# A change to a kernel

A Trainium2 kernel in raw Bass. Each change is traced through the code before it is run; then its result is given, and at the end why.

## The inputs

From the reference program:

~~~python
kernel_name = 'mk_gps_d2_gnn_r16_dc8b11'
~~~

The reference program's inputs, by name, type and shape:

~~~text
x: float32 [6250, 256]
src: int32 [106250]
dst: int32 [106250]
edge_attr_4: float32 [106250, 4]
edge_attr_8: float32 [106250, 8]
node_vec1: float32 [6250, 1]
L0_gnn_W: float32 [256, 256]
L0_gnn_att_src: float32 [4, 64]
L0_gnn_att_dst: float32 [4, 64]
L0_gnn_bias: float32 [256]
L0_mix_w_qkv: float32 [256, 768]
L0_mix_b_qkv: float32 [768]
L0_mix_kln_g: float32 [32]
L0_mix_kln_b: float32 [32]
L0_mix_vln_g: float32 [32]
L0_mix_vln_b: float32 [32]
L0_mix_w1: float32 [256, 256]
L0_mix_b1: float32 [256]
L0_mix_w2: float32 [256, 256]
L0_mix_b2: float32 [256]
L0_ffn_Wr: float32 [256, 8]
L0_ffn_br: float32 [8]
L0_ffn_W1: float32 [8, 256, 512]
L0_ffn_b1: float32 [8, 512]
L0_ffn_W2: float32 [8, 512, 256]
L0_ffn_b2: float32 [8, 256]
L0_ffn_gamma: float32 [256]
L0_ffn_beta: float32 [256]
L1_gnn_sc_w0: float32 [64, 64]
L1_gnn_sc_w1: float32 [64, 64]
L1_gnn_lin1_w0: float32 [64, 64]
L1_gnn_lin1_w1: float32 [64, 64]
L1_gnn_fc_w1: float32 [8, 64]
L1_gnn_fc_w2: float32 [64, 256]
L1_gnn_lin2_w00: float32 [64, 64]
L1_gnn_lin2_w01: float32 [64, 64]
L1_gnn_lin2_w10: float32 [64, 64]
L1_gnn_lin2_w11: float32 [64, 64]
L1_mix_Wqkv: float32 [1536, 256]
L1_mix_Wout: float32 [256, 512]
L1_mix_bout: float32 [256]
L1_ffn_attention_mask: float32 [8, 1, 1, 256]
L1_ffn_wr: float32 [256, 1]
L1_ffn_br: float32 [1]
L1_ffn_w1: float32 [256, 1024]
L1_ffn_b1: float32 [1024]
L1_ffn_w2: float32 [1024, 256]
L1_ffn_b2: float32 [256]
~~~

## The kernel

This version passes the check below. Parts that the changes do not touch are left out, as marked.

~~~python
from contextlib import ExitStack, contextmanager
import concourse.bass as bass
from concourse import mybir
F32 = mybir.dt.float32
I32 = mybir.dt.int32
BF16 = mybir.dt.bfloat16
U32 = mybir.dt.uint32
U16 = mybir.dt.uint16
ALU = mybir.AluOpType
ACT = mybir.ActivationFunctionType
AX = mybir.AxisListType
N = 6250
C = 256
# ... lines 14 to 18 left out
P = 128
# ... lines 20 to 27 left out
W = 64
NPAD = N + W
NB = 2
# ... lines 31 to 107 left out
def ln_apply(nc, v, xn, x, mv, rn, tiles=2):
# ... lines 109 to 114 left out
def front0(env, acc, den, iota, adst_all):
    nc, a, sem, ident, ones, stats = (env[k] for k in ("nc", "a", "sem", "ident", "ones", "stats"))
# ... lines 117 to 120 left out
    with ExitStack() as ctx:
        sb = lambda n, s, d=F32: ctx.enter_context(nc.sbuf_tensor("f0_" + n, s, d))
        pb = lambda n, s: ctx.enter_context(nc.psum_tensor("f0_" + n, s, F32))
# ... lines 124 to 142 left out
        zpad = sb("zpad", [W, 3 * H0], BF16)
        pT, pH, pX, pR = pb("pT", [128, 2, 512]), pb("pH", [128, 2, 512]), pb("pX", [P, NB, 512]), pb("pR", [P, 512])
# ... lines 145 to 153 left out
        with nc.Block() as block:
# ... lines 155 to 201 left out
            def _(pool):
                nc.gpsimd.memset(mhalf[:, :], -0.5)
                nc.gpsimd.memset(zpad[:, :], 0.0).then_inc(s_zp, 1)
                nc.gpsimd.iota(iotaI[:, :], pattern=[[1, W]], base=0, channel_multiplier=0)
# ... lines 206 to 226 left out
            def _(v):
# ... lines 228 to 239 left out
                def floats():
# ... lines 241 to 252 left out
                    for i in range(2):
                        for b in range(NB):
                            last = nc.vector.tensor_scalar(gdiag[:, i, b, :], ident[0:QB, 0:QB], gm[:, b, i:i + 1], None, ALU.mult)
# ... lines 256 to 284 left out
                def split(t0, n, stored):
                    if stored is not None:
# ... lines 287 to 324 left out
            def _(act):
# ... lines 326 to 337 left out
                def turn(u, s, lo):
# ... lines 339 to 341 left out
                    nc.scalar.copy(xnT[:, s, :, :], pT[:, s % 2, 0:2 * CH].rearrange("p (k n) -> p k n", k=2))\
# ... lines 343 to 363 left out
            def _(pe):
                def transposes(u, s, lo):
# ... lines 366 to 368 left out
                    for k in range(2):
                        for t in range(2):
                            last = nc.tensor.transpose(pT[:, s, k * CH + t * R:k * CH + t * R + R],
                                                       xn[:, s, t, 128 * k:128 * k + 128], ident[0:R, 0:R])
# ... lines 373 to 382 left out
                def indices(i):
# ... lines 384 to 386 left out
                    for b in range(NB):
                        for j in range(GT):
                            last = nc.tensor.transpose(pX[:, b, QB * j:QB * (j + 1)],
                                                       stf[:, i, b, :].rearrange("q (p j) -> q p j", j=GT)[:, :, j],
                                                       ident[0:QB, 0:QB])
# ... lines 392 to 431 left out
def one_hots(nc, env, iota, out, g):
    return nc.vector.tensor_tensor(
        out=out, in0=iota.unsqueeze(1).broadcast_to([P, GT, W]),
        in1=env["dstRel"][:, bass.ds(g * GT, GT)].unsqueeze(2).broadcast_to([P, GT, W]), op=ALU.is_equal)
# ... lines 436 to 438 left out
def edges0(env, acc, den, pI, adst_all):
    nc, a, sem, ident, ones = (env[k] for k in ("nc", "a", "sem", "ident", "ones"))
# ... lines 441 to 445 left out
    with ExitStack() as ctx:
        sb = lambda n, s, d=F32: ctx.enter_context(nc.sbuf_tensor("e0_" + n, s, d))
        pb = lambda n, s: ctx.enter_context(nc.psum_tensor("e0_" + n, s, F32))
        ix = sb("ix", [P, SLOTS, GT], I32)
        rows = sb("rows", [P, SLOTS, GT, TAB0])
        dw = sb("dw", [W, SLOTS, 3 * H0], BF16)
        oh = sb("oh", [P, SLOTS, GT, W])
        ohT = sb("ohT", [W, 2, GT, P], BF16)
# ... lines 454 to 456 left out
        ohp = sb("ohp", [P, 3, GT, H0, W])
        wkv = env["wkv0"][:, :].rearrange("p (k n) -> p k n", k=3)
# ... lines 459 to 463 left out
        pT = pb("pT", [128, 1024])
        pE = pb("pE", [P, 512])
        pU = pb("pU", [128, 2, 512])
        pKV, pS = pb("pKV", [128, 512]), pb("pS", [128, 512])
        iota = pI[:, 0:W]
        eq = pI[:, W:W + GT * W].rearrange("p (j n) -> p j n", n=W)
        s_gat = env["s_rows"]
        s_dw = [sem(f"e0_dw{i}") for i in range(SLOTS)]
        s_ix, s_oh, s_T, s_ohT, s_E, s_lg, s_ed, s_p, s_ohp, s_acc, s_add = (
# ... lines 473 to 501 left out
        def one_pass():
            with nc.Block() as block:
# ... lines 504 to 518 left out
                def _(sp):
# ... lines 520 to 556 left out
                    def next_stages():
                        w2, crow = env["b0_w2"], env["b0_crow"]
                        sp.dma_start(w2[:, :, :], a["L0_mix_w2"].rearrange("(k p) n -> p k n", p=128)).then_inc(s_ew, 16)
# ... lines 560 to 592 left out
                    def step(g, s, lo, hi, k):
# ... lines 594 to 598 left out
                        sp.dma_start(dw[:, s, :], env["dst_tab"][bass.ds(base, W), :]).then_inc(s_dw[s], 16)
                        ahead(lo, hi)
                        if k is not None and s == 0:
# ... lines 602 to 605 left out
                def _(act):
# ... lines 607 to 610 left out
                    def turn(g, s, lo):
# ... lines 612 to 614 left out
                        nc.scalar.copy(ohT[:, s % 2, :, :],
                                       pT[0:W, 0:P * GT].rearrange("p (j e) -> p j e", e=P))\
                          .then_inc(s_ohT, 1)
# ... lines 618 to 626 left out
                    def step(g, s, lo, hi, k):
# ... lines 628 to 642 left out
                        if k is not None and s in (1, 4):
                            hold(act, s_kv, 2 * k + 1 + s // 4)
                            nc.scalar.activation(sq[:, :], pKV[0:R, :], ACT.Square).then_inc(s_sq, 1)
                        if k is not None and s in (2, 5):
# ... lines 647 to 652 left out
                def _(v):
# ... lines 654 to 678 left out
                    def centered():
# ... lines 680 to 682 left out
                        nc.vector.scalar_tensor_tensor(out=centre[:, :], in0=env["mask1"][:, :], scalar=-1.0 / 64,
                                                       in1=ident[:, :], op0=ALU.mult, op1=ALU.add)
                        v.wait_ge(s_qw, 32)
                        for s in (1, 2):
                            src = wqkv[:, :, :].rearrange("p k (h s d) -> p k h s d", s=3, d=HD)[:, :, :, s, :]
                            dst = wkv[:, :, (s - 1) * C:s * C].rearrange("p k (h d) -> p k h d", d=HD)
# ... lines 689 to 701 left out
                    def add(g, s):
                        base = v.value_load(baseI[0:1, bass.ds(g, 1)], min_val=0, max_val=N)
                        v.wait_ge(s_acc, g + 1)
                        for q in range(2):
                            w = acc[D0 * q:D0 * (q + 1), :, bass.ds(base, W)]
                            part = pU[D0 * q:D0 * (q + 1), s % 2, 0:4 * W].rearrange("p (k h n) -> p k h n", k=2, h=2)
                            nc.vector.tensor_tensor(out=w, in0=w, in1=part[:, :, q, :], op=ALU.add)
                        w = den[:, bass.ds(base, W)]
                        nc.vector.tensor_tensor(out=w, in0=w, in1=pU[0:H0, s % 2, 4 * W:5 * W], op=ALU.add).then_inc(s_add, 1)
# ... lines 711 to 732 left out
                    def weighted(g, s, lo):
                        v.wait_ge(s_p, g + 1)
                        v.wait_ge(s_eq, g + 1)
                        nc.vector.tensor_tensor(
                            out=ohp[:, s % 3, :, :, :], in0=eq.unsqueeze(2).broadcast_to([P, GT, H0, W]),
                            in1=p[:, s % 3, :, 0:H0].unsqueeze(3).broadcast_to([P, GT, H0, W]), op=ALU.mult)\
# ... lines 739 to 746 left out
                    def fold_rows():
                        v.wait_ge(s_f["qt"], 1)
                        nc.vector.tensor_copy(wqT[:, :, :], pKV[:, :].rearrange("p (g n) -> p g n", g=2)).then_inc(s_f["qtc"], 1)
# ... lines 750 to 752 left out
                        for g in range(2):
                            last = nc.vector.tensor_scalar(kdiag[:, g, :], ident[:, :], ksum[:, g:g + 1], None, ALU.mult)
                        last.then_inc(s_f["kd"], 1)
                    def fold_columns():
                        v.wait_ge(s_f["d"], 1)
                        nc.vector.tensor_copy(dcol[:, :, :], pKV[:, 0:C].rearrange("p (g n) -> p g n", g=2)).then_inc(s_f["dc"], 1)
# ... lines 759 to 780 left out
                    def fold_mixed():
                        v.wait_ge(s_f["m"], 1)
                        nc.vector.tensor_copy(m1[:, :, :], pKV[:, :].rearrange("p (g n) -> p g n", g=2)).then_inc(s_f["mc"], 1)
                    def fold_out():
                        v.wait_ge(s_f["g"], 1)
                        nc.vector.tensor_tensor(out=g0[:, :, :], in0=pKV[:, :].rearrange("p (k n) -> p k n", k=2), in1=w1[:, :, :],
                                                op=ALU.add).then_inc(s_f["gc"], 1)
                        nc.vector.tensor_tensor(out=g0b[:, :], in0=pS[:, 300:302], in1=b1c[:, :], op=ALU.add)
                    def step(g, s, lo, hi, k):
# ... lines 790 to 798 left out
                            fold_queries()
                        if hi <= GROUPS - 3:
                            hots(g + 2, (s + 2) % SLOTS, lo + 2)
                        if lo >= 1:
                            if lo >= 2:
                                v.wait_ge(s_ohp, g - 1)
                            one_hots(nc, env, iota, eq, g - 1).then_inc(s_eq, 1)
                        exponents(g, s, lo)
                        if lo >= 3:
                            add(g - 3, s + 1)
                        if lo >= 1:
                            weighted(g - 1, (s - 1) % SLOTS, lo - 1)
                        if k is not None and s in (1, 4):
                            v.wait_ge(s_sq, 2 * k - 1 + s // 4)
                            nc.vector.tensor_reduce(ss[:, s // 4, :], sq[:, :].rearrange("p (g d) -> p g d", d=HD), AX.X,
                                                    ALU.add).then_inc(s_ss, 1)
                        if k is not None and s in (2, 5):
                            t = s // 5
                            v.wait_ge(s_sd, 2 * k - 1 + t)
                            nc.vector.reciprocal(ri[:, t, :], sd[:, t, :])
                            v.drain()
                            v.wait_ge(s_ks, 2 * k - 1 + t)
                            nc.vector.tensor_tensor(
                                out=kvn[:, t, :, 0:128].rearrange("p q (h d) -> p q h d", d=HD),
                                in0=pKV[0:R, :].rearrange("p (q h d) -> p q h d", q=4, d=HD),
                                in1=ri[:, t, :].rearrange("p (q h) -> p q h", q=4).unsqueeze(3).broadcast_to([R, 4, 4, HD]),
                                op=ALU.mult).then_inc(s_kvn, 1)
                        if lo == LATE:
                            fold_rows()
                        if lo == LATE + 1:
                            fold_columns()
                        if lo == LATE + 4:
                            fold_mixed()
                        if lo == LATE + 5:
                            fold_out()
                        if lo == hi and lo in KEYS:
                            n = KEYS.index(lo)
                            v.wait_ge(s_t1, n + 1)
                            if n >= 2:
                                v.wait_ge(s_td1[n % 2], 16 * (n // 2))
                            nc.vector.tensor_copy(turned1[:, n % 2, :], pKV[:, :]).then_inc(s_tc1, 1)
                            if n < 2:
                                fold_affine(n)
                        if lo == GROUPS - 1:
                            v.wait_ge(s_ohp, g)
                            one_hots(nc, env, iota, eq, g).then_inc(s_eq, 1)
                            weighted(g, s, lo)
                            for i in (2, 1, 0):
                                v.drain()
                                add(g - i, s + i)
                            v.drain()
# ... lines 850 to 855 stand in the diff
                        hold(pe, s_oh, g + 1)
                        for j in range(GT):
                            last = nc.tensor.transpose(pT[0:W, P * j:P * (j + 1)], oh[:, s, j, :], ident[:, :])
                        last.then_inc(s_T, 1)
                    def logits(g, s, lo):
                        pe.wait_ge(s_ohT, g + 1)
                        pe.wait_ge(s_dw[s], (g // SLOTS + 1) * 16)
                        if lo >= 1:
                            pe.wait_ge(s_lg, g)
                        for j in range(GT):
                            last = nc.tensor.matmul(pE[:, 3 * H0 * j:3 * H0 * j + 3 * H0], ohT[:, s % 2, j, :], dw[:, s, :],
                                                    start=True, stop=True)
                        last.then_inc(s_E, 1)
                    def sums(g, s, lo):
                        pe.wait_ge(s_ohp, g + 1)
                        if lo >= 2:
                            pe.wait_ge(s_add, g - 1)
                        for j in range(GT):
                            for k in range(2):
                                nc.tensor.matmul(pU[:, s % 2, 2 * W * k:2 * W * (k + 1)], rows[:, s, j, 128 * k:128 * k + 128],
                                                 ohp[:, s % 3, j, 2 * k:2 * k + 2, :], start=j + k == 0, stop=j == GT - 1,
                                                 skip_group_check=True)
                        for j in range(GT):
                            last = nc.tensor.matmul(pU[0:D0, s % 2, 4 * W:5 * W], p[:, s % 3, j, :], oh[:, s, j, :],
                                                    start=False, stop=j == GT - 1, skip_group_check=True)
                        last.then_inc(s_acc, 1)
                    def products(t):
                        nc.tensor.matmul(pKV[0:R, :], ones[0:1, 0:R], wkv[0:1, 2, :], start=True, stop=False)
                        for i in range(2):
                            last = nc.tensor.matmul(pKV[0:R, :], xk[:, i, t * R:t * R + R], wkv[:, i, :], start=False,
                                                    stop=i == 1)
                        last.then_inc(s_kv, 1)
                    def key_weights(n):
                        if n == 0:
                            pe.wait_ge(s_kw, 32)
                            pe.wait_ge(s_f["dc"], 1)
                        elif n == 2:
                            pe.wait_ge(s_f["gc"], 1)
                        else:
                            pe.wait_ge(s_tc1, n)
                        if n == 4:
                            pe.wait_ge(s_wo, 16)
                        for i in range(4):
                            to = pKV[:, 128 * i:128 * i + 128]
                            if n < 4:
                                for h in range(2):
                                    last = nc.tensor.matmul(to[64 * h:64 * h + 64, :],
                                                            component_columns(wk1[:, n // 2, C * i:C * i + C], n % 2, h),
                                                            centre[:, :], start=True, stop=True)
                            else:
                                f = 512 * (i % 2) + 128 * (2 * (n - 4) + i // 2)
                                last = nc.tensor.transpose(to, wk1[:, 0, f:f + 128], ident[:, :])
# ... lines 908 to 915 left out
                                                    start=False, stop=False, skip_group_check=True)
                        last.then_inc(s_ks, 1)
                    def fold(n):
                        pg = pKV[:, :].rearrange("p (g n) -> p g n", g=2)
                        if n == 0:
                            pe.wait_ge(s_f["wq"], 1)
                            for g in range(2):
                                for k in range(2):
                                    last = nc.tensor.transpose(pg[:, g, 128 * k:128 * k + 128],
                                                               wq[:, k, 128 * g:128 * g + 128], ident[:, :])
                            last.then_inc(s_f["qt"], 1)
                        if n == 1:
                            pe.wait_ge(s_f["qtc"], 1)
                            pe.wait_ge(s_f["kd"], 1)
                            for g in range(2):
                                last = nc.tensor.matmul(pKV[:, 128 * g:128 * g + 128], ones[:, :], kdiag[:, g, :], start=True,
                                                        stop=True)
                            last.then_inc(s_f["d"], 1)
                        if n == 4:
                            pe.wait_ge(s_f["kvT"], 2)
                            pe.wait_ge(s_tc1, 2)
                            pe.wait_ge(s_fw, 16 * 20)
                            for g in range(2):
                                last = nc.tensor.matmul(pg[:, g, :], kvT[:, g, :], w1[:, g, :], start=True, stop=True)
                            last.then_inc(s_f["m"], 1)
                        if n == 5:
                            pe.wait_ge(s_f["mc"], 1)
                            for k in range(2):
                                for g in range(2):
                                    nc.tensor.matmul(pg[:, k, :], wqT[:, g, 128 * k:128 * k + 128], m1[:, g, :],
                                                     start=g == 0, stop=g == 1)
                            for f in range(2):
                                for g in range(2):
                                    last = nc.tensor.matmul(pS[:, 300 + f:301 + f], m1[:, g, 128 * f:128 * f + 128], bqc[:, g:g + 1],
                                                            start=g == 0, stop=g == 1)
                            last.then_inc(s_f["g"], 1)
                    def step(g, s, lo, hi, k):
                        if lo == 0:
                            nc.tensor.matmul(pS[:, 0:260], env["zeros"][0:1, :],
                                             env["zeros"][0:1, 0:65].unsqueeze(1).broadcast_to([1, 4, 65]), start=True,
                                             stop=False, skip_group_check=True).then_inc(s_kv, 1)
                            nc.tensor.matmul(pKV[:, :], env["zeros"][0:1, :],
                                             env["zeros"][0:1, :].unsqueeze(1).broadcast_to([1, 4, 128]), start=True,
                                             stop=True).then_inc(s_kv, 1)
                            pe.wait_ge(s_am, 1)
                            nc.tensor.transpose(pE[0:H0, 0:R], amax[:, :], ident[0:R, 0:R]).then_inc(s_amT, 1)
                            turn(0, 0, 0)
                            pe.wait_ge(s_am1, 1)
                            nc.tensor.transpose(pE[0:1, 128:128 + H0], am1[:, :], ident[0:H0, 0:H0]).then_inc(s_amr, 1)
                            pe.wait_ge(s_amrc, 1)
                            nc.tensor.matmul(pE[:, 256:256 + H0], ones[0:1, :], amr[:, :], start=True, stop=True)\
                              .then_inc(s_amb, 1)
# ... lines 968 to 973 stand in the diff
                            sums(g - 2, (s - 2) % SLOTS, lo - 2)
                        if hi <= GROUPS - 2:
                            logits(g + 1, (s + 1) % SLOTS, lo + 1)
                        if lo == SLOTS and s == 0:
                            pe.wait_ge(s_wq, 1)
                        if k is not None and s == 0:
                            gram(k, 1, 0)
                            pe.wait_ge(s_xk, 16 * k)
                            products(0)
                        if k is not None and s == 3:
                            gram(k, 0, 1)
                            products(1)
                        if lo == LATE:
                            gram(CHUNKS + 1, 1, 0)
                        if LATE <= lo <= LATE + 5:
                            fold(lo - LATE)
                        if lo == hi and lo in KEYS:
                            key_weights(KEYS.index(lo))
                        if lo == GROUPS - 1:
                            sums(g - 1, (s - 1) % SLOTS, lo - 1)
                            sums(g, s, lo)
                    blocks(pe, step)
        window_loop(env, iota, one_pass, s_gat,
                    s_dw + [s_ix, s_oh, s_eq, s_T, s_ohT, s_E, s_lg, s_ed, s_p, s_ohp, s_acc, s_add,
                            s_xk, s_kv, s_sq, s_ss, s_sd, s_kvn, s_ks, s_qw, s_wq,
                            s_am, s_amT, s_am1, s_amr, s_amrc, s_amb, s_gb,
                            s_blank, s_zd, s_ew, s_kw, s_wo, s_t1, s_tc1, s_ld, s_fw] + s_td1 + list(s_f.values()),
                    W, GROUPS, GT, GROUPS)
def row_bc(ap, parts):
    return ap.rearrange("(o n) -> o n", o=1).broadcast_to([parts, ap.shape[0]])
def first_inputs(env):
    a, b = env["wk1"], env["wkv0"]
    return [tuple(t[0:n, i:i + 2 * w].rearrange("p (t c) -> p t c", t=2) for t, n, i, w in (
        (a, R, C * 2 * s, C), ((a, b)[s], R, 4 * C * (1 - s), TAB0), ((a, b)[s], 128, (4 * C) * (1 - s) + 2 * TAB0, CH)))
        for s in range(2)]
def back0(env, acc, den):
    nc, a, sem, ident, ones, stats = (env[k] for k in ("nc", "a", "sem", "ident", "ones", "stats"))
    cv = env["chunk_view"]
    g0, g0b, pself = env["g0"], env["g0b"], env["pself"]
    x_v, tab_v, x1_v = cv(env["x_in"]), cv(env["tab0"]), cv(env["x_d"][0])
    with ExitStack() as ctx:
        sb = lambda n, s, d=F32: ctx.enter_context(nc.sbuf_tensor("b0_" + n, s, d))
        pb = lambda n, s: ctx.enter_context(nc.psum_tensor("b0_" + n, s, F32))
        w2, crow = env["b0_w2"], env["b0_crow"]
        inputs_of = first_inputs(env) + [(sb(f"xt{i}", [R, 2, C]), sb(f"ht{i}", [R, 2, TAB0]), sb(f"xnT{i}", [128, 2, CH]))
                                         for i in (2, 3)]
        xt, ht, xnT = zip(*inputs_of)
        us = sb("us", [128, 2, 2, CH])
        ds_ = sb("ds", [H0, 2, CH])
        warm = sb("warm", [1, 1])
        gT = sb("gT", [128, 2, 2, CH])
# ... lines 1025 to 1035 left out
        pU, pH, pO, pT = (pb("pU", [R, 2, 512]), pb("pH", [128, 2, 512]), pb("pO", [R, 2, 512]), pb("pT", [128, 512]))
# ... lines 1037 to 1050 left out
        with nc.Block() as block:
# ... lines 1052 to 1082 left out
            def _(act):
# ... lines 1084 to 1116 left out
                def turn(u, s, lo):
# ... lines 1118 to 1121 left out
                    for k in range(2):
                        last = nc.scalar.activation(xT[:, s, k, :], pT[:, k * CH:k * CH + CH], ACT.Copy,
# ... lines 1124 to 1157 left out
            def _(v):
# ... lines 1159 to 1172 left out
                def step(u, q, lo, hi):
                    s = q % 2
                    if lo == 0:
# ... lines 1176 to 1190 left out
                        nc.vector.tensor_scalar(crow[:, 3, :], cpart[:, 0, :], ident[0:3, 0:1], None, ALU.mult)
                        v.drain()
                        nc.vector.scalar_tensor_tensor(out=crow[:, 0, :], in0=cpart[:, 1, :], scalar=ident[0:3, 1:2],
                                                       in1=crow[:, 3, :], op0=ALU.mult, op1=ALU.add)
                        v.drain()
                        for t in range(2):
                            nc.vector.scalar_tensor_tensor(out=crow3[:, t, :], in0=cpart[:, 2, :], scalar=ident[0:3, 2:3],
# ... lines 1198 to 1244 left out
            def _(pe):
                def front(u, q, s, lo):
# ... lines 1247 to 1249 left out
                    for t in range(2):
                        for k in range(2):
                            nc.tensor.transpose(pU[:, s, t * C + 128 * k:t * C + 128 * k + 128],
                                                us[:, s, k, t * R:t * R + R], ident[:, :])
# ... lines 1254 to 1256 left out
                    for t in range(2):
                        n = 2 * CH + t * H0
                        last = nc.tensor.transpose(pH[0:R, s, n:n + H0], ds_[:, s, t * R:t * R + R], ident[0:H0, 0:H0])
# ... lines 1260 to 1266 left out
                def turn(u, s, lo):
# ... lines 1268 to 1270 left out
                    for k in range(2):
                        for t in range(2):
                            last = nc.tensor.transpose(pT[:, k * CH + t * R:k * CH + t * R + R],
                                                       xn1[:, s, t, 128 * k:128 * k + 128], ident[0:R, 0:R])
                    last.then_inc(s_T, 1)
                def step(u, r, lo, hi):
# ... lines 1277 to 1288 left out
                    for t in range(2):
                        for f in range(2):
                            last = nc.tensor.matmul(pO[:, s, t * C:(t + 1) * C], gT[:, s, f, t * R:t * R + R], w2[:, f, :],
# ... lines 1292 to 1298 left out
def ffn0(env, z):
    nc, a, sem, ident, ones, stats = (env[k] for k in ("nc", "a", "sem", "ident", "ones", "stats"))
    cv = env["chunk_view"]
    x1_v, x2_v = cv(env["x_d"][0]), cv(env["x_d"][1])
    NF = 2 * F0 // 128
    with ExitStack() as ctx:
        sb = lambda n, s, d=F32: ctx.enter_context(nc.sbuf_tensor("m_" + n, s, d))
        pb = lambda n, s: ctx.enter_context(nc.psum_tensor("m_" + n, s, F32))
        w1 = sb("w1", [128, 2, 2, F0])
        w2 = sb("w2", [128, NF, C])
# ... lines 1309 to 1327 left out
        pH, pO, pT = pb("pH", [128, NF // 2, 512]), pb("pO", [R, 512]), pb("pT", [128, 512])
        st = z[0:QB1, 2, 0:2 * NB * GE1].bitcast(I32).rearrange("q (i b e) -> q i b e", i=2, b=NB)
        gm = sb("gm", [QB1, 2, NB, SUB])
        at = [0]
# ... lines 1332 to 1360 left out
        with nc.Block() as block:
            @block.sync
            def _(sp):
# ... lines 1364 to 1381 left out
                def experts():
# ... lines 1383 to 1390 left out
                    for j, e in enumerate(es):
                        sp.dma_start(w2[:, j * NF // 2:(j + 1) * NF // 2, :],
# ... lines 1393 to 1447 left out
            def _(act):
# ... lines 1449 to 1461 left out
                def turn(u, s, lo):
# ... lines 1463 to 1466 left out
                    nc.scalar.copy(xT[:, s, :, :], pT[:, 0:2 * CH].rearrange("p (k n) -> p k n", k=2)).then_inc(s_xT, 1)
# ... lines 1468 to 1508 left out
            def _(v):
# ... lines 1510 to 1587 left out
                nc.vector.tensor_copy(wB[:, :], pT[:, 0:2])
                v.drain()
                v.wait_ge(s_w2, 64)
                for j in range(2):
                    w = w2[:, j * NF // 2:(j + 1) * NF // 2, :]
# ... lines 1593 to 1657 left out
            def _(pe):
# ... lines 1659 to 1662 left out
                nc.tensor.matmul(pT[:, 0:2], ones[0:1, :], sm[0:1, 6:8], start=True, stop=True).then_inc(s_l, 1)
                def indices(i):
# ... lines 1665 to 1667 left out
                    for b in range(NB):
                        view = stf[:, i, b, :].rearrange("q (s p j) -> q s j p", s=SUB, j=ST)
                        for t in range(T1):
                            last = nc.tensor.transpose(pX[:, b, QB1 * t:QB1 * (t + 1)], view[:, t // ST, t % ST, :],
                                                       ident[0:QB1, 0:QB1])
                    if i == 0:
                        pe.wait_ge(s_lin, 96)
                        for t in range(2):
                            last = nc.tensor.transpose(pAt[:, CHUNKS * t:CHUNKS * t + CHUNKS], attr_raw[:, t:CH:2],
                                                       ident[0:CHUNKS, 0:CHUNKS])
# ... lines 1678 to 1692 left out
                def output(u, s, lo):
                    if lo >= 1:
                        pe.wait_ge(s_Or, u)
                    for t in range(2):
                        for f in range(NF):
                            if t == 0 and f % 2 == 0:
                                pe.wait_ge(s_g, NF // 2 * u + f // 2 + 1)
                            last = nc.tensor.matmul(pO[:, t * C:(t + 1) * C], hT[:, s % 2, f, t * R:t * R + R], w2[:, f, :],
                                                    start=f == 0, stop=f == NF - 1)
                    last.then_inc(s_O, 1)
                def turn(u, s, lo):
# ... lines 1704 to 1706 left out
                    for k in range(2):
                        for t in range(2):
                            last = nc.tensor.transpose(pT[:, k * CH + t * R:k * CH + t * R + R],
                                                       xn2[:, s, t, 128 * k:128 * k + 128], ident[0:R, 0:R])
# ... lines 1711 to 1743 left out
def edges1(env, z):
    nc, a, sem, ident = (env[k] for k in ("nc", "a", "sem", "ident"))
    srcI, baseI = env["srcI"], env["baseI"]
    PAIRS = T1 // 2
    QW = SUB * W1
    HID = 512
    with ExitStack() as ctx:
        sb = lambda n, s, d=F32: ctx.enter_context(nc.sbuf_tensor("e1_" + n, s, d))
        pb = lambda n, s: ctx.enter_context(nc.psum_tensor("e1_" + n, s, F32))
# ... lines 1753 to 1757 left out
        w1, w2 = env["e1_w1"], env["e1_w2"]
# ... lines 1759 to 1762 left out
        wkv = sb("wkv", [128, 2, 2 * HID])
# ... lines 1764 to 1769 left out
        pT = pH[0:8 * T1, P * PAIRS:P * (PAIRS + 1)]
        pW, pU, pKV, pS = pb("pW", [P, 4, 512]), pb("pU", [128, 512]), pb("pKV", [128, 512]), pb("pS", [128, 512])
        iota = pW[:, 3, C:C + W1]
        eq = pW[:, 3, C + W1:C + W1 + T1 * W1].rearrange("p (j n) -> p j n", n=W1)
        woT = wkv[:, 0, :].rearrange("p (g c) -> p g c", g=4)
        wq = wkv[:, 1, :].rearrange("p (g c) -> p g c", g=4)
# ... lines 1776 to 1779 left out
        s_ix, s_T, s_esT, s_F, s_h, s_W, s_msg, s_eq, s_oh, s_acc, s_us, s_flip, s_add = (
            sem("e1_" + n) for n in ("ix", "T", "esT", "F", "silu", "W", "msg", "equal", "oh", "acc", "copied", "flip",
                                     "added"))
        s_wk, s_xk, s_kv, s_read, s_ab, s_sd, s_ri, s_vs, s_gram, s_cp = (
# ... lines 1784 to 1792 left out
        def in_chunks(hi):
            return hi < LAST
        def behind_chunk(lo):
            return PER <= lo < LAST + PER
        def one_pass():
            with nc.Block() as block:
# ... lines 1799 to 1813 left out
                def _(sp):
                    def chunk(c):
                        sp.dma_start(xk[:, :, :], env["xnT_d"][2][:, :, bass.ds(c * CH, CH)]).then_inc(s_xk, 16)
                    def step(g, r, lo, hi, c):
# ... lines 1818 to 1824 left out
                        if lo == 1:
                            chunk(0)
                            sp.dma_start(wkv[:, :, :], env["wkv1_d"]).then_inc(s_wk, 16)
                        if in_chunks(hi) and lo >= PER and s == 3:
# ... lines 1829 to 1845 left out
                def _(act):
# ... lines 1847 to 1850 left out
                    def attributes(g, s, lo):
# ... lines 1852 to 1854 left out
                        nc.scalar.copy(esT[:, s % 2, :], pT).then_inc(s_esT, 1)
# ... lines 1856 to 1867 left out
                    def squares(c, n, lo):
# ... lines 1869 to 1872 left out
                        nc.scalar.copy((kc, vc)[b][0:R, t, :], pKV[0:R, :]).then_inc(s_cp, 1)
                        act.wait_ge(s_cp, 4 * c + n + 1)
                        for h in range(8):
                            head = pKV[0:R, 64 * h:64 * h + 64]
                            last = nc.scalar.activation(head, head, ACT.Square, accum_out=(ssk, ssv)[b][:, t, h:h + 1])
                        last.then_inc(s_read, 1)
# ... lines 1879 to 1881 left out
                    def scaled(c, t):
                        hold(act, s_ri, 2 * c + t + 1)
                        hold(act, s_read, 4 * c + 2 * t + 2)
# ... lines 1885 to 1888 left out
                    def step(g, r, lo, hi, c):
# ... lines 1890 to 1898 left out
                        if in_chunks(hi) and q >= 1:
# ... lines 1900 to 1908 left out
                        if in_chunks(hi) and q == 3:
                            root(c, 0)
                        if in_chunks(hi) and q == 4:
                            scaled(c, 0)
                        for n in range(2):
                            if lo == LAST + 7 + 2 * n:
                                act.wait_ge(s_M, n + 1)
                                nc.scalar.copy(kc[:, n, :], pKV[:, :]).then_inc(s_m1, 1)
                        if lo == LAST + 11:
                            act.wait_ge(s_G, 1)
                            nc.scalar.copy(env["g0"][:, :, :], pKV[:, :].rearrange("p (k c) -> p k c", k=2))
# ... lines 1920 to 1924 left out
                def _(v):
# ... lines 1926 to 1935 left out
                    def variances(c, t):
                        v.wait_ge(s_read, 4 * c + 2 * t + 2)
# ... lines 1938 to 1944 left out
                    def step(g, r, lo, hi, c):
# ... lines 1946 to 1982 left out
                        if in_chunks(hi) and q in (2, 4):
                            variances(c, q // 2 - 1)
                        if in_chunks(hi) and q == 3:
# ... lines 1986 to 1989 left out
                            v.wait_ge(s_gram, 2 * CHUNKS)
                            for d in range(4):
                                last = nc.vector.scalar_tensor_tensor(
                                    out=dT[:, d, :], in0=pS[:, 128 * d:128 * d + 128], scalar=64.0 / N,
                                    in1=env["mask1"][:, :], op0=ALU.mult, op1=ALU.mult)
                            last.then_inc(s_dT, 1)
                        if lo == GROUPS1 - 1:
                            bases = [base_of(g, i) for i in range(SUB)]
                            for i in range(SUB):
                                add(g, lo, i, bases[i])
                            v.drain()
                    turns(v, step)
                @block.tensor
                def _(pe):
                    def front(g, s, lo, c):
                        if lo >= 1:
                            pe.wait_ge(s_h, g)
                        hold(pe, s_es[s], (c + 1) * 32)
                        nc.tensor.transpose(pT, es[:, s, :, :].rearrange("p j f -> p (j f)"), ident[:, :])\
                          .then_inc(s_T, 1)
                    def first(g, r):
                        hold(pe, s_esT, g + 1)
                        for i in range(PAIRS):
                            last = nc.tensor.matmul(pH[:, P * i:P * (i + 1)], w1[:, i, :], esT[:, r % 2, :],
                                                    start=True, stop=True)
                        last.then_inc(s_F, 1)
                    def second(g, r, lo, i):
                        if i == 0:
                            pe.wait_ge(s_h, g + 1)
                            if lo >= 1:
                                pe.wait_ge(s_msg, g * PAIRS)
                        elif i == 1:
                            pe.wait_ge(s_oh, g + 1)
                        else:
                            pe.wait_ge(s_msg, g * PAIRS + 1)
                        for n in range(2):
                            last = nc.tensor.matmul(region(i)[:, n, :], hT[64 * n:64 * n + 64, r % 2, i, :],
                                                    w2[64 * n:64 * n + 64, :], start=True, stop=True)
                        last.then_inc(s_W, 1)
                    def sums(g, r, lo):
                        pe.wait_ge(s_msg, (g + 1) * PAIRS)
                        pe.wait_ge(s_oh, g + 1)
                        if lo >= 1:
                            hold(pe, s_add, SUB * g)
                        for j in range(ST):
                            for c in range(4):
                                for i in range(SUB):
                                    m = msg[:, r % 2, ST * i + j, :, :]
                                    u8 = pU[W1 * i:W1 * i + W1, :].rearrange("p (b c) -> p b c", b=8)
                                    last = nc.tensor.matmul(
                                        u8[:, 0:8:2, :] if c == 0 else u8[:, 1:2 + 2 * c:2 * c, :], oh[:, r % 2, ST * i + j, c, :],
# ... lines 2041 to 2046 stand in the diff
                            last = nc.tensor.transpose(pU[:, QW * k:QW * k + QW], us[:, 128 * k:128 * k + 128],
                                                       ident[0:QW, 0:QW])
                        last.then_inc(s_flip, 1)
                    def products(c, n, lo):
                        t, b = n // 2, n % 2
                        if lo == 0:
                            pe.wait_ge(s_wk, 16)
                        if n == 0:
                            pe.wait_ge(s_xk, 16 * (c + 1))
                        if lo >= 1:
                            pe.wait_ge(s_read, 4 * c + n)
                        for k in range(2):
                            last = nc.tensor.matmul(pKV[0:R, :], xk[:, k, t * R:t * R + R], wkv[:, k, HID * b:HID * b + HID],
                                                    start=k == 0, stop=k == 1)
                        last.then_inc(s_kv, 1)
                    def gram(c, t):
                        pe.wait_ge(s_vs, 2 * c + t + 1)
                        for d in range(4):
                            last = nc.tensor.matmul(pS[:, 128 * d:128 * d + 128], vc[0:R, t, 128 * d:128 * d + 128],
                                                    kc[0:R, t, 128 * d:128 * d + 128], start=False, stop=False,
                                                    skip_group_check=True)
                        last.then_inc(s_gram, 1)
                    def fold(n):
                        if n == 0:
                            pe.wait_ge(s_wf, 32)
                            pe.wait_ge(s_dT, 1)
                        else:
                            pe.wait_ge(s_m1, n)
                        for i in range(2):
                            d = 2 * n + i
                            last = nc.tensor.matmul(pKV[:, C * i:C * i + C], dT[:, d, :], woT[:, d, :], start=True, stop=True)
                        last.then_inc(s_M, 1)
                    def folded():
                        pe.wait_ge(s_m1, 2)
                        for k in range(2):
                            for h in range(2):
                                for d in range(4):
                                    last = nc.tensor.matmul(pKV[64 * h:64 * h + 64, C * k:C * k + C],
                                                            component_columns(wq[:, d, :], k, h), m1[:, d, :],
                                                            start=d == 0, stop=d == 3)
                        last.then_inc(s_G, 1)
                    def step(g, r, lo, hi, c):
                        q = r % PER
                        if lo == 0:
                            nc.tensor.matmul(pS[:, :], env["zeros"][0:1, :],
                                             env["zeros"][0:1, :].unsqueeze(1).broadcast_to([1, 4, 128]), start=True, stop=False,
                                             skip_group_check=True)
                            front(0, 0, 0, 0)
                            first(0, 0)
                        second(g, r, lo, 0)
                        if hi <= GROUPS1 - 2:
                            front(g + 1, (q + 1) % PER, lo + 1, c + (1 if q == PER - 1 else 0))
                        if lo >= 1:
                            sums(g - 1, r + 1, lo - 1)
                        second(g, r, lo, 1)
                        if hi <= GROUPS1 - 2:
                            first(g + 1, r + 1)
                        second(g, r, lo, 2)
                        if lo >= 1:
# ... lines 2106 to 2111 stand in the diff
                            if lo == LAST + 6 + 2 * n:
                                fold(n)
                        if lo == LAST + 10:
                            folded()
                        if lo == GROUPS1 - 1:
                            sums(g, r, lo)
                            flip(g)
                            pe.drain()
                    turns(pe, step)
        window_loop(env, env["iotaW"][:, :], one_pass, s_gat,
                    s_es + [s_ix, s_T, s_esT, s_F, s_h, s_W, s_msg, s_eq, s_oh, s_acc, s_us, s_flip, s_add,
                            s_wk, s_xk, s_kv, s_read, s_ab, s_sd, s_ri, s_vs, s_gram, s_cp, s_wf, s_dT, s_M, s_m1, s_G, s_wl],
                    W1, GROUPS1, T1, SLOTS1 * SUB)
def second_inputs(env):
    return [(env[n][0:R, 0:2 * C].rearrange("p (t c) -> p t c", t=2),
             env[n][:, 2 * C:2 * C + 2 * CH].rearrange("p (k n) -> p k n", k=2)) for n in ("keys", "values")]
def back1(env, z):
    nc, a, sem, ident, stats, attr = (env[k] for k in ("nc", "a", "sem", "ident", "stats", "attr"))
    cv = env["chunk_view"]
    x2_v, xn_v, out_v = cv(env["x_d"][1]), cv(env["xn3"]), cv(env["out"])
    wsel = env["wsel"]
    with ExitStack() as ctx:
        sb = lambda n, s, d=F32: ctx.enter_context(nc.sbuf_tensor("b1_" + n, s, d))
        pb = lambda n, s: ctx.enter_context(nc.psum_tensor("b1_" + n, s, F32))
        sc_w, lin2, wr, br = (env["b1_" + n] for n in ("sc", "lin2", "wr", "br"))
        xt, xnT = zip(*second_inputs(env), (sb("xt", [R, 2, C]), sb("xnT", [128, 2, CH])))
        zs = sb("zs", [128, 2, 4, CH])
        ga = sb("ga", [R, 2, 2, C])
        ya = sb("ya", [R, 2, C])
        x3 = sb("x3", [R, 2, 2, C])
        yy = sb("yy", [R, 2, 2, C])
        xn = sb("xn", [R, 2, 2, C])
        pr = sb("pr", [R, 2, C])
        bn, mv, ve, mhalf = sb("bn", [R, 2, 6]), sb("mv", [R, 2, 2]), sb("ve", [R, 2]), sb("mhalf", [R, 2])
        rn = sb("rn", [R, 2, 3, 2])
        pA, pB = pb("pA", [R, 2, 512]), pb("pB", [R, 2, 512])
        s_ld = [sem(f"b1_load{i}") for i in range(3)]
        s_st = [sem("b1_store0"), sem("b1_store1")]
        s_zs, s_A, s_ga, s_x3, s_var, s_rstd, s_rn, s_xn, s_y, s_pr = (
            sem("b1_" + n) for n in ("zs", "A", "gated", "x3", "var", "rstd", "scales", "xn", "y", "weighted"))
        def loaded(eng, u, q, lo):
            if q == 2:
                eng.wait_ge(s_ld[q], (u // 3 + 1) * 48)
            elif lo >= 2:
                eng.wait_ge(s_ld[q], (u // 3) * 48)
        with nc.Block() as block:
            @block.sync
            def _(sp):
                def load(u, s):
                    rows_dma(sp, xt[s][:, :, :], x2_v[u], s_ld[s])
                    sp.dma_start(xnT[s][:, :, :], env["xnT_d"][2][:, :, bass.ds(u * CH, CH)]).then_inc(s_ld[s], 16)
# ... lines 2163 to 2294 left out
def ffn1(env):
    nc, a, sem, ident, ones, wsel = (env[k] for k in ("nc", "a", "sem", "ident", "ones", "wsel"))
    NF = F1 // 128
# ... lines 2298 to 2304 left out
    tiles = lambda u: 1 if u == UNITS - 1 else 2
    with ExitStack() as ctx:
        sb = lambda n, s, d=F32: ctx.enter_context(nc.sbuf_tensor("o_" + n, s, d))
        pb = lambda n, s: ctx.enter_context(nc.psum_tensor("o_" + n, s, F32))
        w1 = sb("w1", [128, 2, F1])
        w2 = sb("w2", [128, NF, C])
        b1 = sb("b1", [128, NF])
        b2 = sb("b2", [R, C])
        onesB, before, beforeB = sb("onesB", [R, R], BF16), sb("before", [R, 2, R]), sb("beforeB", [R, 2, R], BF16)
# ... lines 2314 to 2321 left out
        above, same = sb("above", [R, TILES]), sb("same", [R, TILES])
# ... lines 2323 to 2326 left out
        both = sb("both", [R, 2, TILES], BF16)
# ... lines 2328 to 2350 left out
        pT = pb("pT", [128, 512])
# ... lines 2352 to 2357 left out
        def select(v):
# ... lines 2359 to 2422 left out
            nc.vector.tensor_copy(totb[:, :], pT[0:2 * TILES, 0:1].broadcast_to([2 * TILES, R])).then_inc(s_colb, 1)
# ... lines 2424 to 2465 left out
        with nc.Block() as block:
            @block.sync
            def _(sp):
                sp.dma_start(w1[:, :, :], a["L1_ffn_w1"].rearrange("(k p) f -> p k f", p=128)).then_inc(s_w, 16)
                sp.dma_start(b1[:, :], a["L1_ffn_b1"].rearrange("(f p) -> p f", p=128)).then_inc(s_w, 16)
                sp.dma_start(w2[:, :, :], a["L1_ffn_w2"].rearrange("(f p) n -> p f n", p=128)).then_inc(s_w, 16)
# ... lines 2472 to 2530 left out
            def _(act):
# ... lines 2532 to 2541 left out
                def inputs(u):
# ... lines 2543 to 2546 left out
                    nc.scalar.copy(xnT[:, u % 2, :, 0:n],
                                   pT[:, 0:2 * CH].rearrange("p (k n) -> p k n", k=2)[:, :, 0:n]).then_inc(s_xT, 1)
# ... lines 2549 to 2563 left out
            def _(pe):
# ... lines 2565 to 2571 left out
                nc.tensor.matmul(pT[0:2 * TILES, 0:1], marks, onesB[:, 0:1], start=True, stop=True).then_inc(s_col, 1)
# ... lines 2573 to 2592 left out
                def turn(u):
# ... lines 2594 to 2596 left out
                    for k in range(2):
                        for t in range(tiles(u)):
                            last = nc.tensor.transpose(pT[:, k * CH + t * R:k * CH + t * R + R],
                                                       xg[:, u % 4, t, 128 * k:128 * k + 128], ident[0:R, 0:R])
# ... lines 2601 to 2616 left out
                for u in range(UNITS):
# ... lines 2618 to 2621 left out
                    for t in range(tiles(u)):
                        for f in range(NF):
                            if t == 0 and f % 2 == 0:
                                pe.wait_ge(s_g, NF // 2 * u + f // 2 + 1)
                            last = nc.tensor.matmul(pO[:, u % 2, t * C:(t + 1) * C], hT[:, u % 2, f, t * R:t * R + R],
                                                    w2[:, f, :], start=f == 0, stop=f == NF - 1)
# ... lines 2628 to 2673 left out
def gps_kernel(nc, a, out):
# ... lines 2675 to 2678 left out
    with nc.allow_non_contiguous_dma(reason="bias columns and rows of a strided weight"), ExitStack() as ctx:
        sb = lambda n, s, d=F32: ctx.enter_context(nc.sbuf_tensor(n, s, d))
        env = dict(
# ... lines 2682 to 2691 left out
            ident=sb("ident", [128, 128]), ones=sb("ones", [128, 128]), zeros=sb("zeros", [1, 128]),
# ... lines 2693 to 2701 left out
            iotaI=sb("iota_i", [P, W], I32), iotaW=sb("iota", [P, W]))
        env["s_rows"] = [ctx.enter_context(nc.semaphore(f"edge_rows{i}")) for i in range(SLOTS)]
        ident, ones, zeros = env["ident"], env["ones"], env["zeros"]
        with phase(env):
            s_zero = env["sem"]("const_zeroed")
            with nc.Block() as block:
                @block.gpsimd
                def _(pool):
                    nc.gpsimd.memset(ident[:, :], 0.0).then_inc(s_zero, 1)
# ... lines 2711 to 2713 left out
                    nc.gpsimd.affine_select(out=ident[:, :], in_=ident[:, :], compare_op=ALU.not_equal, fill=1.0,
                                            base=0, pattern=[[-1, 128]], channel_multiplier=1)
                    pool.drain()
        with ExitStack() as first:
            acc = first.enter_context(nc.sbuf_tensor("sum0", [128, 2, NPAD], F32))
            den = first.enter_context(nc.sbuf_tensor("den0", [H0, NPAD], F32))
            env["b0_w2"] = first.enter_context(nc.sbuf_tensor("b0_w2", [128, 2, C], F32))
            env["b0_crow"] = first.enter_context(nc.sbuf_tensor("b0_crow", [3, 4, C], F32))
            env["mask0"] = first.enter_context(nc.sbuf_tensor("head_mask", [128, 128], F32))
            env["wk1"], env["wkv0"] = (first.enter_context(nc.sbuf_tensor(n, [128, w], F32))
                                       for n, w in (("key_weights", 8 * C), ("kv_weights", 6 * C)))
            with phase(env), nc.psum_tensor("window0", [P, 512], F32) as pI, \
                    nc.sbuf_tensor("dst_logits", [R, TILES, 8], F32) as adst_all:
                front0(env, acc, den, pI[:, 0:W], adst_all)
# ... lines 2728 to 2762 left out
~~~

## The check

Each version is built for the chip and then run in the instruction-level simulator with its race detector on. The run must end, and the outputs must be finite and agree with the reference within bounds. A version can fail by a data race, a semaphore race, a deadlock, NaN or inf, wrong values, a read of memory that it has not written, or a refusal by the build. The simulator fills memory that was never written with NaN and refuses most reads of bytes that still belong to an earlier tile. The race detector takes semaphore waits and drains, with what follows from them, as order. Queue order serves between TensorE's matmuls and transposes, except in the row-tile case below; on another engine it does not order a compute instruction's write after an earlier compute instruction's read, whatever the distance. It also counts as data races, when nothing orders them, two engines on one PSUM bank and 32-partition quadrant, reads included; two matmuls from different row tiles of one tiling mode into one bank and quadrant; and two Pool instructions in which different Q7 cores both read or both write the same 16 partitions, the cores being counted from each operand's start partition. A wait on an engine's compute instruction covers its earlier compute instructions. Most reads of SBUF or PSUM bytes last written under another tensor's name are refused, padding included.

## Change 1, to the kernel above

~~~diff
--- before.py
+++ after.py
@@ -850,6 +850,10 @@
                     blocks(v, step)
                 @block.tensor
                 def _(pe):
+                    def busy(g):
+                        pe.wait_ge(s_ohT, g)
+                        for n in range(2):
+                            nc.tensor.matmul(pT[0:W, 512 * n:512 * n + 512], ident[:, 0:W], wkv[:, n, :], start=True, stop=True)
                     def turn(g, s, lo):
                         if lo >= 1:
                             pe.wait_ge(s_ohT, g)
@@ -968,6 +972,8 @@
                             turn(1, 1, 1)
                             pe.wait_ge(s_amrc, 2)
                             logits(0, 0, 0)
+                        if k is not None and s in (1, 2, 4):
+                            busy(g + 2)
                         if hi <= GROUPS - 3:
                             turn(g + 2, (s + 2) % SLOTS, lo + 2)
                         if lo >= 2:
@@ -2041,6 +2047,10 @@
                                         m[:, 0:4, :] if c == 0 else m[:, 3 + c:8:4 - c, :],
                                         start=j + c == 0, stop=j == ST - 1, skip_group_check=True)
                         last.then_inc(s_acc, 1)
+                    def busy(c):
+                        pe.wait_ge(s_read, 4 * c + 4)
+                        for n in range(3):
+                            nc.tensor.matmul(pKV[:, 0:C], w2[0:64, 0:128], w2[0:64, :], start=True, stop=True)
                     def flip(g):
                         pe.wait_ge(s_us, g + 1)
                         for k in range(4):
@@ -2106,6 +2116,8 @@
                             flip(g - 1)
                         if in_chunks(hi) and q < 4:
                             products(c, q, lo)
+                        if in_chunks(hi) and q >= 4:
+                            busy(c)
                         if behind_chunk(lo) and q in (0, 2):
                             gram(c - 1, q // 2)
                         for n in range(2):
~~~

### Trace

1. The hunks, in order.
- Hunk 1, edges0 PE: new `busy(g)` waits `s_ohT >= g`, then two fp32 matmuls write `pT[0:W, 0:512]` and `pT[0:W, 512:1024]`, reading `ident[:, 0:W]` and `wkv[:, n, :]`.
- Hunk 2: `busy(g + 2)` is called when `k is not None and s in (1, 2, 4)`, just ahead of `turn(g + 2, ...)`.
- Hunk 3, edges1 PE: new `busy(c)` waits `s_read >= 4c + 4`, then three matmuls write `pKV[:, 0:C]` from `w2[0:64, ...]`.
- Hunk 4: `busy(c)` is called when `in_chunks(hi) and q >= 4`, after `flip(g - 1)`.

2. Legality in hunk 1. `wkv0` is `[128, 6*C]`, split with k=3, so `wkv[:, n, :]` is 128 by 512. `ident[:, 0:64]` gives K=128, M=64. Each output is 64 partitions by 512 fp32, and `pT` is `[128, 1024]`, so n=0 fills one bank and n=1 the next. The Trainium skill, "PSUM — Partial Sum Buffer", allows one matmul output up to one bank of 512 fp32. Both operands are SBUF fp32. No new space is taken.

3. Does busy overwrite `pT` while ScalarE reads it? The copy `nc.scalar.copy(ohT..., pT[0:W, 0:P * GT]...)` raises `s_ohT` by 1 per group. At step g, PE has issued turns 0 to g+1. `busy(g + 2)` waits `s_ohT >= g + 2`, meaning copies 0 to g+1 are complete. At g=7 this is 9, the same value `turn(9)` waits for next. The following copy must wait for the transposes of turn g+2, which raise `s_T` after busy. The ACT wait lines are left out. The value already exists in `turn`, so no new cycle arises while `hi <= GROUPS - 3`. Whether a chunk step can have g+2 above GROUPS depends on `blocks`, which is left out; `fold(lo - LATE)` up to LATE+5 follows `gram(CHUNKS + 1, 1, 0)`, which places the chunks earlier.

4. Values in `pT`. `turn` then transposes into `pT[0:W, P*j:P*(j+1)]` for every j, overwriting all bytes the copy reads. Matmuls complete in program order according to the Trainium skill, "TensorE: Matmul & The Clock Gate". Both use K=128 from partition 0, so the row tile is the same. Junk outside `0:P*GT` is never read.

5. Who writes `wkv` before busy reads it? VectorE `centered()` writes it. PE has `if lo == SLOTS and s == 0: pe.wait_ge(s_wq, 1)` directly ahead of the first `products(0)`, which reads the same `wkv[:, i, :]`. The VectorE waits `2 * k - 1 + s // 4` give 1 at s=1 with k=1, so k starts at 1, in the block with g=6 to 11 (SLOTS is 6 by `s in (2, 5)`). The first busy is at g=7, after that wait. Later reuse of `wkv0` by `first_inputs` concerns loads after the chunks; busy at s=4 of the last chunk comes after `products(1)` at s=3. For a later write into `wkv0` inside edges0, later PE increments (`s_ks`, `s_acc`) cover busy.

6. Legality in hunk 3. `w2[0:64, 0:128]` gives K=64, M=128. `second` uses `w2[64*n:64*n+64, :]` as a moving operand; `region` is left out, but `pW[:, 3, C:...]` holding iota and `msg` with 8 by 32 fit a width of 256, matching `pKV[:, 0:C]`.

7. Engines on `pKV` in edges1. ScalarE `squares` copies and squares `pKV[0:R, :]`, raising `s_read` once per n, four per chunk. Busy waits 4c+4: c=0 gives 4, a middle c=10 gives 44, all reads of chunk c. The next read follows `products(c+1, 0)`, which waits the same 4(c+1) and overwrites with `start=k == 0`. Columns 0:512 are rewritten on rows 0:R. Deadlock question: where ScalarE issues `squares(c, 3)` is left out. VectorE `variances(c, 1)` at q=4 waits `s_read >= 4c + 2 + 2`, the same value at the same step, so the count arrives at q=4. PE waits late in its step, after `second`, `first` and `flip`; ScalarE at q=4 depends on `products(c, 3)` from q=3.

8. Row tiles on the `pKV` bank. Busy has K=64, so it runs in a 64-row tiling at row 0. `products` and `fold` have K=128, another tiling mode. The check counts only different row tiles of one tiling mode. The other K=64 matmuls, `hT[64*n:...]` with n=1 at row 64, write `region(i)` in `pW`, other banks. All three busy matmuls share row tile 0. Ordering of busy against `products(c, 3)` also follows from `s_read`.

9. Weighing. Both additions write junk that later PE writes replace before any read, and both waits repeat existing values. The riskiest access is the edges1 busy write into `pKV`, closed by `pe.wait_ge(s_read, 4 * c + 4)`. Residual risks are an earlier wait on `s_read` forming a cycle and the mixed tiling on `pKV`. The version is expected to pass.

Verdict before the run: it passes the check (chance of passing: 77 in 100).

### Result

The version passed the check. It also gave the right result on a Trainium2 chip.

## Why change 1 passed

A near version failed with a data race:

~~~text
PsumBankConflict: PSUM bank conflict (core 0): PE WRITE(e1_pKV) and the earlier PE WRITE(e1_pKV) both use PSUM bank 6, partitions 0-31, and nothing orders them: the earlier instruction is PE instruction #6644 and engine PE is only synchronized with PE instructions through #6632. PSUM collision: two Tensor Engine matmuls from different row tiles (stationary operands at SBUF partitions 0 and 64, tiling mode 64x128) write the same PSUM bank quadrant (partitions 0-127 and 0-127) without ordering. The PE array runs different row tiles of one tiling mode concurrently; on trn2 this is NRT error 1004 (PSUM_COLLISION) at 4 or more fp32 columns per matmul and silently wrong sums at 1-2 columns.
[cut]
~~~

From that version to this one:

~~~diff
--- before.py
+++ after.py
@@ -2051,6 +2051,5 @@
                         pe.wait_ge(s_read, 4 * c + 4)
                         for n in range(3):
-                            nc.tensor.matmul(pKV[:, 0:C], w2[64 * (n % 2):64 * (n % 2) + 64, 0:128],
-                                             w2[64 * (n % 2):64 * (n % 2) + 64, :], start=True, stop=True)
+                            nc.tensor.matmul(pKV[:, 0:C], w2[0:64, 0:128], w2[0:64, :], start=True, stop=True)
                     def flip(g):
                         pe.wait_ge(s_us, g + 1)
~~~

The weak spot is the edges1 `busy(c)`, with three K=64 matmuls into `pKV[:, 0:C]`. The deciding rule stands in the check and the message, and the Trainium skill's "PSUM — Partial Sum Buffer" agrees. Different row tiles of one tiling mode run concurrently and must not write one bank and quadrant unordered.

The near version read `w2[64 * (n % 2):64 * (n % 2) + 64, 0:128]`, starting at partitions 0, 64 and 0 for n = 0, 1, 2. The message names stationary operands at partitions 0 and 64, mode 64x128, both writing `e1_pKV` in bank 6. The pair is likely n=0 (#6644) and n=1. `pe.wait_ge(s_read, 4 * c + 4)` stands ahead of the loop, so nothing ordered them.

This version uses `w2[0:64, 0:128]` each time. That is one row tile, where queue order serves. `second` also alternates row tiles, but into `region(i)[:, n, :]`, likely separate banks; `region` is not printed.

The `s_read` wait keeps `busy` behind ScalarE's four `squares` of chunk c. `products` or `fold` then overwrites the junk with `start=k == 0` or `start=True`. In edges0, `pe.wait_ge(s_ohT, g)` holds `busy` behind the copy out of `pT`. No run without either wait is shown.

The trace in hindsight. The forecast was right. Step 8 decided it: "All three busy matmuls share row tile 0".

Step 5, "directly ahead of the first `products(0)`", is false: `gram(k, 1, 0)` and `pe.wait_ge(s_xk, 16 * k)` stand between, though the order holds. Step 6, "`msg` with 8 by 32", is false: in `sums`, `u8` splits the 512 columns of `pU` with `b=8` into blocks of 64, and `m[:, 0:4, :]` fills `u8[:, 0:8:2, :]`, so `m` is 8 by 64 and does not give the width of `w2`. Step 7, "The next read follows `products(c+1, 0)`", fails for the last chunk. There `fold(0)` rewrites `pKV` before `nc.scalar.copy(kc[:, n, :], pKV[:, :])`.

Steps 3, 5, 6, 7 and 8 rested on left-out lines or guesses: ScalarE's waits, `blocks`, SLOTS as 6, the width of `w2`, `region`. The result settles both open doubts: no cycle on `s_read`, and no conflict reported for the mixed tiling on `pKV`.

To carry over. When filler matmuls with K below 128 are added into one PSUM bank, check that their operands all start at the same partition, since different row tiles of one tiling mode are not ordered by the queue. Check also that a wait covers the bank's last reader and that a starting matmul overwrites the junk on every trip, the last included.
